# A change to a kernel

A Trainium2 kernel in raw Bass. Each change is traced through the code before it is run; then its result is given, and at the end why.

## The inputs

From the reference program:

~~~python
kernel_name = 'mk_hybrid_d4_jaxref_r8_c849c6'
~~~

The reference program's inputs, by name, type and shape:

~~~text
L0_attn_a_x: float32 [2, 1024, 128]
L0_attn_a_Wq: float32 [128, 128]
L0_attn_a_bq: float32 [128]
L0_attn_a_Wk: float32 [128, 128]
L0_attn_a_bk: float32 [128]
L0_attn_a_Wv: float32 [128, 128]
L0_attn_a_bv: float32 [128]
L0_attn_a_Wo: float32 [128, 128]
L0_attn_a_bo: float32 [128]
L0_attn_b_Wq: float32 [128, 128]
L0_attn_b_Wk: float32 [128, 32]
L0_attn_b_Wv: float32 [128, 32]
L0_attn_b_Wo: float32 [128, 128]
L0_ffn_w1: float32 [128, 512]
L0_ffn_b1: float32 [512]
L0_ffn_w2: float32 [512, 128]
L0_ffn_b2: float32 [128]
L1_attn_a_ln1_w: float32 [128]
L1_attn_a_ln1_b: float32 [128]
L1_attn_a_conv_w: float32 [128, 1, 4]
L1_attn_a_conv_b: float32 [128]
L1_attn_a_qk_w: float32 [128, 128]
L1_attn_a_v_w: float32 [128, 128]
L1_attn_a_g_w: float32 [128, 128]
L1_attn_a_g_b: float32 [128]
L1_attn_a_o_w: float32 [128, 128]
L1_attn_a_onorm_w: float32 [128]
L1_attn_a_onorm_b: float32 [128]
L1_attn_a_gamma_attn: float32 [16, 1, 1]
L1_attn_a_ln2_w: float32 [128]
L1_attn_a_ln2_b: float32 [128]
L1_attn_a_gate_w: float32 [512, 128]
L1_attn_a_up_w: float32 [512, 128]
L1_attn_a_down_w: float32 [128, 512]
L1_attn_a_gamma1: float32 [128]
L1_attn_a_gamma2: float32 [128]
L1_attn_b_Wq: float32 [128, 128]
L1_attn_b_bq: float32 [128]
L1_attn_b_Wk: float32 [128, 128]
L1_attn_b_bk: float32 [128]
L1_attn_b_Wv: float32 [128, 128]
L1_attn_b_bv: float32 [128]
L1_attn_b_Wo: float32 [128, 128]
L1_attn_b_bo: float32 [128]
L1_ffn_wqkv: float32 [2, 128, 1536]
L1_ffn_q_scale: float32 [2, 64]
L1_ffn_k_scale: float32 [2, 64]
L1_ffn_wo: float32 [2, 512, 128]
L1_ffn_ln_g: float32 [2, 128]
L1_ffn_ln_b: float32 [2, 128]
L1_ffn_w1: float32 [2, 128, 682]
L1_ffn_b1: float32 [2, 682]
L1_ffn_w2: float32 [2, 341, 128]
L1_ffn_b2: float32 [2, 128]
L2_attn_a_Wq: float32 [128, 128]
L2_attn_a_bq: float32 [128]
L2_attn_a_Wk: float32 [128, 128]
L2_attn_a_bk: float32 [128]
L2_attn_a_Wv: float32 [128, 128]
L2_attn_a_bv: float32 [128]
L2_attn_a_Wo: float32 [128, 128]
L2_attn_a_bo: float32 [128]
L2_attn_b_ln_g: float32 [128]
L2_attn_b_ln_b: float32 [128]
L2_attn_b_sq_w: float32 [128, 128]
L2_attn_b_sq_b: float32 [128]
L2_attn_b_srw_w: float32 [128, 128]
L2_attn_b_srw_b: float32 [128]
L2_attn_b_res_scale: float32 [1]
L2_attn_b_in_proj_w: float32 [128, 512]
L2_attn_b_conv_w: float32 [256, 4]
L2_attn_b_conv_b: float32 [256]
L2_attn_b_x_proj_w: float32 [256, 40]
L2_attn_b_dt_w: float32 [8, 256]
L2_attn_b_dt_b: float32 [256]
L2_attn_b_A_log: float32 [256, 16]
L2_attn_b_D: float32 [256]
L2_attn_b_out_proj_w: float32 [256, 128]
L2_ffn_W_fc: float32 [512, 128]
L2_ffn_ln_w: float32 [512]
L2_ffn_ln_b: float32 [512]
L2_ffn_W_proj: float32 [128, 512]
L3_attn_a_Wq: float32 [8, 128, 128]
L3_attn_a_bq: float32 [8, 128]
L3_attn_a_Wk: float32 [8, 128, 128]
L3_attn_a_bk: float32 [8, 128]
L3_attn_a_Wv: float32 [8, 128, 128]
L3_attn_a_bv: float32 [8, 128]
L3_attn_a_Wo: float32 [8, 128, 128]
L3_attn_a_bo: float32 [8, 128]
L3_attn_a_g1: float32 [8, 128]
L3_attn_a_be1: float32 [8, 128]
L3_attn_a_g2: float32 [8, 128]
L3_attn_a_be2: float32 [8, 128]
L3_attn_a_W1: float32 [8, 128, 512]
L3_attn_a_c1: float32 [8, 512]
L3_attn_a_W2: float32 [8, 512, 128]
L3_attn_a_c2: float32 [8, 128]
L3_attn_a_gf: float32 [128]
L3_attn_a_bef: float32 [128]
L3_attn_b_theta_log: float32 [64]
L3_attn_b_nu_log: float32 [64]
L3_attn_b_gamma_log: float32 [64]
L3_attn_b_B_re: float32 [64, 128]
L3_attn_b_B_im: float32 [64, 128]
L3_attn_b_C_re: float32 [128, 64]
L3_attn_b_C_im: float32 [128, 64]
L3_attn_b_D: float32 [128]
L3_ffn_ln1_scale: float32 [128]
L3_ffn_ln1_shift: float32 [128]
L3_ffn_wq: float32 [128, 128]
L3_ffn_wk: float32 [128, 128]
L3_ffn_wv: float32 [128, 128]
L3_ffn_wo: float32 [128, 128]
L3_ffn_bo: float32 [128]
L3_ffn_ln2_scale: float32 [128]
L3_ffn_ln2_shift: float32 [128]
L3_ffn_gate_w: float32 [128, 8]
L3_ffn_w1: float32 [8, 128, 256]
L3_ffn_w2: float32 [8, 128, 256]
L3_ffn_w3: float32 [8, 256, 128]
~~~

## The kernel

This version passes the check below. Parts that the changes do not touch are left out, as marked.

~~~python
import numpy as np
import concourse.bass as bass
from concourse import mybir
# ... lines 4 to 9 stand in the diff
PLAN = ["L0a", "L0f", "L0b", "L0f", "L1a", "L1f0", "L1f1", "L1b", "L1f0", "L1f1", "L2a", "L2f", "L2m", "L2f",
        "L3a0", "L3a1", "L3a2", "L3a3", "L3a4", "L3a5", "L3a6", "L3a7", "L3f", "L3l", "L3f"]
HID = 341
# ... lines 13 to 17 left out
def const_arrays():
    eye = np.eye(128, dtype=np.float32)
    blk = lambda n: np.kron(np.eye(128 // n), np.ones((n, n))).astype(np.float32)
# ... lines 21 to 23 left out
    blkc = lambda n: np.kron(np.eye(128 // n), np.ones((n, 1))).astype(np.float32)
    sgn = np.ones((128, 1), np.float32)
    sgn[64:] = -1
    return [("C", eye - np.float32(1 / 128)), ("AVG", np.full((128, 128), 1 / 128, np.float32)),
            ("ONE", np.ones((128, 128), np.float32)), ("I", eye), ("BLK8", blk(8)), ("BLK8C", blkc(8)), ("BLK64C", blkc(64)),
            ("MHALF", np.full((128, 64), -0.5, np.float32)),
            ("TRI", tri.reshape(128, 64)), ("E", np.full((128, 1), np.e, np.float32)), ("SGN", sgn), ("ZERO", np.zeros((128, 1), np.float32)), ("EPS6", np.full((128, 1), 1e-6, np.float32))]
def three(a):
    out = np.zeros((128, a.shape[1]), np.float32)
    out[:3 * len(a)] = np.concatenate([a, a, a])
    return out
def half_arrays():
# ... lines 36 to 38 left out
    band = np.where(own, c % 64 <= i % 64, c % 64 >= i % 64)
    k = np.arange(128)[None, :]
    pad = np.zeros((128, 4096), np.float32)
# ... lines 42 to 48 stand in the diff
    cos, sin = np.cos(ang).T, np.sin(ang).T
    sg = np.where(np.arange(128) % 2 == 0, -1.0, 1.0)[:, None]
    cq, sq = np.repeat(cos, 2, axis=0), np.repeat(sin, 2, axis=0) * sg
# ... lines 52 to 185 left out
    at, where = 0, {}
# ... lines 187 to 197 left out
        self.flags, self.name, self.line, self.at = flags, name, None, {}
    def up(self, key=None, by=1):
        self.line = self.flags.line_of(self.name)
        self.line[1] += by
        self.at[key] = self.newest()
        return (self.line[0], by)
    def also(self, key):
        self.at[key] = self.newest()
    def on(self, key):
        return (None, 0) if COUNTING[0] else self.at[key]
    def newest(self):
        return (self.line[0], self.line[1])
COUNTING = [True]
LINES = ("w_in0", "w_in1", "qk_in0", "qk_in1", "qk_in2", "x_in", "consts_in", "out_done")
class Flags:
    def __init__(self, nc, ctx):
        self.nc, self.ctx, self.all, self.lines, self.engine = nc, ctx, {}, {}, None
# ... lines 215 to 218 left out
    def line_of(self, name):
        called = name if name in LINES else name.split("_")[0] + "_" + self.engine
        if called not in self.lines:
            self.lines[called] = [self.ctx.enter_context(self.nc.semaphore(called)), 0]
# ... lines 223 to 234 left out
    def wait_ge(self, sem, value):
        if self.seen.get(id(sem), 0) < value:
            self.seen[id(sem)] = value
            self.e.wait_ge(sem, value)
def deal(places, items):
    return {item: places[n % len(places)] for n, item in enumerate(items)}
# ... lines 241 to 245 left out
def attention_order(causal):
# ... lines 247 to 249 left out
    wide = lambda p: (min(512, 128 * (p[1] + 1) - p[3]) if causal else 512) + 90
# ... lines 251 to 253 left out
    for n, (k, qc, kti, nk) in enumerate(units):
# ... lines 255 to 281 left out
    rest = [x[0] for x in waiting]
    for z, x in enumerate(list(waiting)):
        waiting[z] = (x[0] - max(rest) + 4,) + x[1:]
    for h in range(halves):
# ... lines 286 to 288 left out
        if p2 and u:
            put("back", 0, u - 1)
# ... lines 291 to 298 left out
    put("back", 0, len(units) - 1)
# ... lines 300 to 306 left out
def program(nc, plan, wall, half, pad, xin, out):
    where, _ = places(plan)
    ctx = ExitStack()
    with ctx:
        def sb(name, n):
            return ctx.enter_context(nc.sbuf_tensor(name, [128, n], F32))
        SLOT = max(where[s][1] for s in plan)
        X = sb("X", 2048)
# ... lines 315 to 321 stand in the diff
        MBT = ctx.enter_context(nc.sbuf_tensor("MBT", [128, 1024], BF16))
        SV = sb("SV", 6 * 64)
        PS = ctx.enter_context(nc.psum_tensor("PS", [128, 4096], F32))
        F = Flags(nc, ctx)
# ... lines 326 to 328 left out
        free = {}
        order = {causal: attention_order(causal) for causal in (False, True)}
        units_of = {causal: attention_units(causal) for causal in (False, True)}
        def bank(k, n=512):
            return PS[:, 512 * k:512 * k + n]
        def slot(k, n=512):
            return TP[:, 512 * k:512 * k + n]
        def big(k, n=1):
            return AR[:, 2048 * k:2048 * (k + n)]
        def C(name):
# ... lines 339 to 345 stand in the diff
            names = where[plan[s]][2]
            return lambda n: WS[s % 2][:, names[n][0]:names[n][0] + names[n][1]]
        def x_ready(s, c):
# ... lines 349 to 353 left out
        def mm(e, o, *pairs):
            for n, (l, r) in enumerate(pairs):
                t = e.matmul(o, l, r, start=(n == 0), stop=(n == len(pairs) - 1))
            return t
        def stt(e, o, a, s, b, f1, f2):
            return e.scalar_tensor_tensor(out=o, in0=a, scalar=s, in1=b, op0=f1, op1=f2)
        def copy(e, o, i):
            return e.activation(o, i, ACT.Copy, scale=1.0)
        def ln_pe(e, w, k, src, ready, chunks, A, B, sq=(0, 1, 2, 3)):
            for c in chunks:
# ... lines 364 to 366 left out
                for i in range(4):
                    t = e.transpose(bank(A[c])[:, ts_(i)], src[:, ts_(4 * c + i)], C("I"))
# ... lines 369 to 372 left out
            for c in chunks:
                w.wait_ge(*F.ln_normal.on((k, c)))
                w.wait_ge(*free[B[c]])
                for i in range(4):
                    t = e.transpose(bank(B[c])[:, ts_(i)], slot_of(sq[c])[:, ts_(i)], C("I"))
                t.then_inc(*F.ln_back.up((k, c)))
                free[B[c]] = F.ln_out.on((k, c))
        def ln_stats(c):
            sums = LNS[:, 36 * c:36 * c + 24].rearrange("p (i n) -> p i n", i=4)
            mean = LNS[:, 36 * c + 24:36 * c + 32].rearrange("p (i n) -> p i n", i=4)
            return sums, mean, LNS[:, 36 * c + 32:36 * c + 36], SV[:, 4 * c:4 * c + 4]
        def ln_act(e, w, k, dst, chunks, A, B, g=None, b=None, sq=(0, 1, 2, 3)):
            def outward(c):
                w.wait_ge(*F.ln_back.on((k, c)))
                if g is None:
                    copy(e, dst[:, cs(c)], bank(B[c])).then_inc(*F.ln_out.up((k, c)))
# ... lines 389 to 416 left out
        def ln_pool(e, w, k, chunks):
            for c in chunks:
# ... lines 419 to 423 left out
                e.tensor_tensor(rstd, rstd, C("MHALF")[:, 0:4], ALU.pow).then_inc(*F.pool_step.up())
# ... lines 425 to 439 left out
        def parts3(e, w, parts, f, rest):
            e.tensor_copy(parts[0], f).then_inc(*F.dve_step.up())
            w.wait_ge(*F.dve_step.newest())
            e.tensor_tensor(rest, f, parts[0], ALU.subtract).then_inc(*F.dve_step.up())
            w.wait_ge(*F.dve_step.newest())
# ... lines 445 to 462 stand in the diff
            w.wait_ge(*F.dve_step.newest())
            e.tensor_tensor(u, u, v, ALU.mult).then_inc(*F.dve_step.up())
            w.wait_ge(*F.dve_step.newest())
            e.tensor_scalar(u, u, -0.5, 1.5, ALU.mult, ALU.add).then_inc(*F.dve_step.up())
            w.wait_ge(*F.dve_step.newest())
            e.tensor_tensor(v, u, y, ALU.mult).then_inc(*F.rsqrt_root.up(k))
        def rsqrt_act(e, w, k, v, y):
            e.activation(y, v, ACT.Ln, bias=0.0, scale=1.0).then_inc(*F.act_step.up())
            w.wait_ge(*F.act_step.newest())
            e.activation(y, y, ACT.Exp, bias=0.0, scale=-0.5).then_inc(*F.rsqrt_guess.up(k))
# ... lines 473 to 489 left out
        def la_pe(e, w, k, n, ready, W, chunks, banks, own, ones, added):
# ... lines 491 to 495 left out
            mm(e, bank(at["bias"], 256), (C("ONE")[0:1, :], W("bkv")[0:1, :])).then_inc(*F.la_bias.up((k, z)))
# ... lines 497 to 514 left out
            w.wait_ge(*F.la_ones.on(ones))
# ... lines 516 to 536 left out
            for c in chunks:
# ... lines 538 to 540 left out
                turned(e, bank(b), slot_of(rows[c])).then_inc(*F.la_turned.up((k, c)))
            yield
            for c in chunks:
                b = at["turn", c]
                w.wait_ge(*F.la_rows.on((k, c)))
                mm(e, bank(b), (H["EXP8"], turned_rows(slot_of(rows[c])))).then_inc(*F.la_wide.up((k, c)))
# ... lines 547 to 555 left out
        def slot_of(k):
            return slot(k) if k < 8 else AR[:, 20480 + 512 * (k - 8):20992 + 512 * (k - 8)]
# ... lines 558 to 560 left out
        def la_act(e, w, k, W, chunks, banks, own):
# ... lines 562 to 565 left out
            copy(e, la_bkv(chunks), bank(at["bias"], 256)).then_inc(*F.la_bias_copied.up((k, z)))
            for n, i in enumerate(pairs):
# ... lines 568 to 582 left out
            for d in bs:
                w.wait_ge(*F.la_kvm.on((k, d)))
                copy(e, SM[:, d:d + 1], bank(at["m", d])[:, 128:129]).then_inc(*F.la_col.up((k, d)))
            yield
            for c in chunks:
                w.wait_ge(*F.la_num.on((k, c)))
                copy(e, slot_of(num[c]), bank(at["num", c])).then_inc(*F.la_num_copied.up((k, c)))
            yield
            for c in chunks:
                w.wait_ge(*F.la_turned.on((k, c)))
                copy(e, turned_rows(slot_of(rows[c])), bank(at["turn", c])[0:48, :]).then_inc(*F.la_rows.up((k, c)))
# ... lines 594 to 596 left out
        def la_dve(e, w, k, W, chunks, banks, own, add):
# ... lines 598 to 602 left out
            for i in pairs:
# ... lines 604 to 610 left out
                stt(e, kk[:, 128 * i:128 * i + 256], slot_of(x[i])[:, 0:256], 1.0, slot_of(f[i])[:, 0:256],
# ... lines 612 to 614 left out
            for c in chunks:
                w.wait_ge(*F.la_q_relu.on((k, c)))
                stt(e, q[:, cs(c)], slot_of(qe[c]), 1.0, slot_of(qr[c]), ALU.min, ALU.add).then_inc(*F.la_phi.up((k, c)))
            yield
            for d in bs:
                w.wait_ge(*F.la_m.on((k, d)))
                e.tensor_tensor(KVM[:, ts_(d)], bank(at["m", d], 128), C("BLK8"), ALU.mult).then_inc(*F.la_kvm.up((k, d)))
                w.wait_ge(*F.la_col.on((k, d)))
                e.tensor_scalar(KSM[:, 16 * d:16 * d + 16], C("BLK8C"), SM[:, d:d + 1], None, ALU.mult).then_inc(*F.la_ks.up((k, d)))
            yield
            for c in chunks:
                v = SV[:, 64 + 64 * c:128 + 64 * c]
# ... lines 627 to 631 left out
                stacked(e, w, v, slot_of(rows[c])).then_inc(*F.la_parts.up((k, c)))
# ... lines 633 to 690 left out
        def add_x(s, b):
            def add(e, w, c, p):
                if b is None:
                    e.tensor_tensor(X[:, cs(c)], p, X[:, cs(c)], ALU.add).then_inc(*x_done[c].up(s))
                else:
                    stt(e, X[:, cs(c)], p, b, X[:, cs(c)], ALU.add, ALU.add).then_inc(*x_done[c].up(s))
# ... lines 697 to 732 left out
        def split_dve(e, w, k, n, parts, c, f, bias):
            rest = slot(5 + n % 3)
# ... lines 735 to 737 left out
            stt(e, rest, f, bias, parts[0][:, cs(c)], ALU.add, ALU.subtract).then_inc(*F.split_rest.up((k, n)))
            w.wait_ge(*F.split_rest.on((k, n)))
            e.tensor_copy(parts[1][:, cs(c)], rest).then_inc(*F.split_middle.up((k, n)))
        def split_pool(e, w, k, n, parts, c):
            w.wait_ge(*F.split_middle.on((k, n)))
            e.tensor_tensor(parts[2][:, cs(c)], slot(5 + n % 3), parts[1][:, cs(c)], ALU.subtract).then_inc(*F.split_low.up((k, n)))
        def pads_sp(e, w, s):
            for c in ALL:
                w.wait_ge(*x_ready(s - 1, c))
            for z in range(3):
                for g in range(2):
                    e.dma_start(Q5[z][64 * g:64 * g + 3, :, :], pad[3:6, 0:2048]).then_inc(*qk_in[z].up(("pad", s, g, 0), 16))
                    e.dma_start(K5[z][64 * g:64 * g + 3, :, :], pad[0:3, 0:2048]).then_inc(*qk_in[z].up(("pad", s, g, 1), 16))
        def fetch_sp(e, w, s, k):
            z, b, a = k % 3, k // 4, k % 4
            if k >= 3:
                w.wait_ge(*F.at_score.on((s, "end", k - 3)))
                for g in range(2):
                    e.dma_start(Q5[z][64 * g:64 * g + 3, :, :], pad[3:6, 0:2048]).then_inc(*qk_in[z].up(("pad", s, k, g), 16))
# ... lines 757 to 762 left out
        def attention_pe(e, w, s, V, vhead, causal, wo, added):
            units = units_of[causal]
            for kind, n, *args in order[causal]:
                if kind == "max":
# ... lines 767 to 778 left out
                    if diag:
                        for g in range(2):
                            e.matmul(bank(ring(n + g))[:, m - 128:m], H["I"], H["LOWQ"], start=False, stop=True).then_inc(
# ... lines 782 to 856 left out
        def attention_act(e, w, s, scale, causal):
            units = units_of[causal]
            for kind, n, *args in order[causal]:
# ... lines 860 to 882 left out
                if kind == "turn":
                    c = args[0]
                    w.wait_ge(*F.at_turned.on((s, c)))
                    copy(e, ATTT[:, cs(c)], bank(ring(n))).then_inc(*F.at_out.up((s, c)))
# ... lines 887 to 946 left out
        def project_v_act(e, w, s, V, heads, banks):
            w.wait_ge(*F.v_ones.on(s))
            for i in range(0, 16, 2):
                dst = V[:, i, 0:9 * heads].rearrange("p (h d) -> p h d", d=9)[:, :, 0:8]
                w.wait_ge(*F.v_mm.on((s, i)))
                copy(e, dst, bank(banks[i % len(banks)], 8 * heads).rearrange("p (h d) -> p h d", d=8)).then_inc(*F.v_act.up((s, i)))
# ... lines 953 to 1063 left out
        def glu_pe(e, w, k, n, ready, gate, up, down, m_all, banks, added):
            at, h = glu_places(m_all, banks)
            for c in range(5):
# ... lines 1067 to 1077 left out
                if c >= 1:
# ... lines 1079 to 1081 left out
                    mm(e, bank(b), *[(down[:, ts_(m)], slot(h[c - 1, m])) for m in range(m_all)]).then_inc(*F.glu_down.up((k, c - 1)))
                    free[b] = added(c - 1)
                yield
        def glu_act(e, w, k, f, bias, m_all, banks):
            at, h = glu_places(m_all, banks)
            for c in ALL:
                for m in range(m_all):
# ... lines 1089 to 1092 left out
                    if bias is None:
                        e.activation(slot(h[c, m]), bank(at["gate", c, m]), f).then_inc(*F.glu_bent.up((k, c, m)))
                    else:
                        e.activation(slot(h[c, m]), bank(at["gate", c, m]), f, bias=bias[:, m:m + 1]).then_inc(*F.glu_bent.up((k, c, m)))
                yield
        def glu_dve(e, w, k, bias, m_all, banks, add):
            at, h = glu_places(m_all, banks)
            for c in range(5):
                if c < 4:
                    for m in range(m_all):
                        hh, p = slot(h[c, m]), bank(at["up", c, m])
# ... lines 1104 to 1107 left out
                        else:
                            stt(e, hh, p, bias[:, m:m + 1], hh, ALU.add, ALU.mult).then_inc(*F.glu_h.up((k, c, m)))
# ... lines 1110 to 1113 left out
        def l1a_pe(e, w, s, W):
# ... lines 1115 to 1125 left out
            for c in ALL:
                w.wait_ge(*F.conv_k_squared.on((s, c)))
                w.wait_ge(*free[c])
                for i in range(4):
                    t = mm(e, bank(c)[:, 16 * i:16 * i + 16], (slot(c)[:, ts_(i)], C("BLK8C")))
# ... lines 1131 to 1136 left out
            for c in ALL:
                w.wait_ge(*F.conv_parts.on((s, c)))
                w.wait_ge(*free[c])
                turned(e, bank(c), slot(4 + c)).then_inc(*F.conv_turned.up((s, c)))
            for c in ALL:
                w.wait_ge(*F.conv_rows.on((s, c)))
                mm(e, bank(c), (H["EXP8"], turned_rows(slot(4 + c)))).then_inc(*F.conv_wide.up((s, c)))
# ... lines 1144 to 1152 left out
        def l1a_act(e, w, s, W):
            n, xc, v, g, h = big(0), big(3), big(6), big(7), big(11)
            drain(ln_act(e, w, (s, 1), h, ALL, LA, LB, W("ln1_w"), W("ln1_b")))
            for c in (1, 3):
                w.wait_ge(*F.ln_out.on(((s, 1), c)))
                copy(e, HP[:, c // 2, 515:1027], h[:, cs(c)]).then_inc(*F.conv_in_act.up((s, c)))
            w.wait_ge(*F.conv_zero.on(s))
            for c in ALL:
                w.wait_ge(*F.conv_qk.on((s, c)))
                e.activation(slot(c), bank(c), ACT.Square).then_inc(*F.conv_k_squared.up((s, c)))
                copy(e, KPAD[:, c // 2, 1 + 512 * (c % 2):513 + 512 * (c % 2)], bank(c)).then_inc(*F.conv_k.up((s, c)))
# ... lines 1164 to 1167 left out
            rsqrt_act(e, w, s, SM[:, 0:256], slot(0, 256))
            for c in ALL:
                w.wait_ge(*F.conv_v.on((s, c)))
                copy(e, v[:, cs(c)], bank(4 + c)).then_inc(*F.conv_v_copied.up((s, c)))
            for c in ALL:
                w.wait_ge(*F.conv_turned.on((s, c)))
                copy(e, turned_rows(slot(4 + c)), bank(c)[0:48, :]).then_inc(*F.conv_rows.up((s, c)))
            for c in ALL:
                w.wait_ge(*F.conv_o.on((s, c)))
                copy(e, xc[:, cs(c)], bank(4 + c)).then_inc(*F.conv_o_copied.up((s, c)))
# ... lines 1178 to 1180 left out
        def l1a_dve(e, w, s, W):
# ... lines 1182 to 1184 left out
            e.tensor_tensor_scan(dec[:, 1:1024], W("gam").to_broadcast([128, 1023]), C("ZERO").to_broadcast([128, 1023]), 1.0,
# ... lines 1186 to 1195 left out
            for b in range(2):
# ... lines 1197 to 1200 left out
                for j in range(3):
                    w.wait_ge(*F.dve_step.newest())
                    t = stt(e, o, HP[:, b, j:j + 1024], W("cw")[:, j:j + 1], o, ALU.mult, ALU.add)
# ... lines 1204 to 1207 left out
            rsqrt_dve(e, w, s, SM[:, 0:256], slot(0, 256), slot(1, 256))
            w.wait_ge(*F.rsqrt_root.on(s))
            for c in ALL:
                stacked(e, w, SM[:, 64 * c:64 * c + 64], slot(4 + c)).then_inc(*F.conv_parts.up((s, c)))
# ... lines 1212 to 1216 left out
            for b in range(2):
# ... lines 1218 to 1230 left out
                e.tensor_tensor_scan(v[:, t_], C("ONE")[:, 0:1].to_broadcast([128, 1024]), s1[:, t_], 0.0, ALU.mult, ALU.add).then_inc(*F.dve_step.up())
# ... lines 1232 to 1237 left out
            for c in ALL:
                w.wait_ge(*F.ln_out.on(((s, 2), c)))
                stt(e, x1[:, cs(c)], h[:, cs(c)], W("gamma1"), n[:, cs(c)], ALU.mult, ALU.add).then_inc(*F.conv_x1.up((s, c)))
            drain(ln_dve(e, w, (s, 3), ALL, LA))
            def add(e, w, c, p):
                stt(e, x1[:, cs(c)], p, W("gamma2"), x1[:, cs(c)], ALU.mult, ALU.add).then_inc(*F.conv_x2.up((s, c)))
# ... lines 1244 to 1267 left out
        PW = [big(9)[:, 256 * i:256 * i + 256].rearrange("p (g t) -> p g t", g=2) for i in range(4)]
        PTR = [big(9)[:, 1024 + 256 * i:1280 + 256 * i].rearrange("p (g t) -> p g t", g=2) for i in range(3)]
        PARTS = [AR[:, 22528 + 512 * i:23040 + 512 * i] for i in range(2)]
        OB = AR[:, 23552:25600].rearrange("p (r t) -> p r t", r=4)
# ... lines 1272 to 1307 stand in the diff
            return deal((5, 6, 7), items)
        def unit(u):
            c, n = u // 16, u % 16
            return c, n // 4, n % 4
        def shift_act(e, w, k, src, ready, c):
            w.wait_ge(*ready(c))
            copy(e, big(1)[0:64, cs(c)], src[0:64, cs(c)]).then_inc(*F.half_copied.up((k, c)))
        def shift_dve(e, w, k, src, ready, c):
            h, first = big(1), 512 * c + (1 if c % 2 == 0 else 0)
# ... lines 1317 to 1319 left out
            e.tensor_copy(h[64:128, first:512 * c + 512], src[64:128, first - 1:512 * c + 511]).then_inc(*F.half_shifted.up((k, c)))
# ... lines 1321 to 1325 left out
        def l1f_pe(e, w, s, W):
            h, at = big(1), l1f_banks()
            shifted = lambda c: [F.half_copied.on(((s, 1), c)), F.half_shifted.on(((s, 1), c))]
            norm = {c: ln_pe(e, w, (s, 1), h, shifted, [c], {c: 4}, {c: 4}, {c: 12 + (c + 1) % 2}) for c in ALL}
# ... lines 1330 to 1334 left out
            def dense(items):
                for x in items:
                    name, c, j = x
                    if name in ("a", "b"):
                        r, z = ITEMS[j]
# ... lines 1340 to 1346 left out
                            t.then_inc(*F.head_mm_turned.up((s, c, j)))
                            free[k] = F.head_sin.on((s, c, j))
                        else:
# ... lines 1350 to 1363 stand in the diff
                        mm(e, bank(k), (h[:, ts_(4 * c + j)], W("v"))).then_inc(*F.head_v.up((s, c, j)))
                        free[k] = F.head_v_copied.on((s, c, j))
                    if name == "turn":
# ... lines 1367 to 1379 stand in the diff
                    if name == "ln":
                        next(norm[c])
                    if name == "back":
                        drain(norm[c])
            def scores(u, g):
# ... lines 1385 to 1387 left out
                e.matmul(sv[:, g, :], H["I"], H["BAND0" if top else "BAND"], start=True, stop=False)
# ... lines 1389 to 1404 left out
            for u in SLOTS:
                first, second = l1f_dense(u)
                if 0 <= u < 64:
                    c, r, i = unit(u)
                    if i == 0 and r == 0:
                        w.wait_ge(*F.head_k.on((s, c, 3)))
                        w.wait_ge(*F.head_sum.on((s, c, 7)))
# ... lines 1412 to 1434 left out
                dense(first)
                if 0 <= u - 2 < 64:
# ... lines 1437 to 1439 left out
                    for g in range(2):
                        t = e.transpose(pv[:, g, :], pw[:, g, :], C("I"))
                    t.then_inc(*F.win_turned.up((s, u - 2)))
                dense(second)
# ... lines 1444 to 1447 left out
            next(norm[3])
            next(glu)
            drain(norm[3])
            drain(glu)
        def l1f_act(e, w, s, W):
            h, x1, at = big(1), big(10), l1f_banks()
            norm = {c: ln_act(e, w, (s, 1), h, [c], {c: 4}, {c: 4}, W("lg"), W("lb"), {c: 12 + (c + 1) % 2}) for c in ALL}
            added = lambda c: F.win_x1.on((s, c))
            for c in ALL:
                shift_act(e, w, (s, 0), big(0), l1f_x(s), c)
            for u in SLOTS:
                first, second = l1f_dense(u)
# ... lines 1460 to 1466 stand in the diff
                    for g in range(2):
                        t = e.activation(pw[:, g, :], sv[:, g, :], ACT.Exp, bias=nm[:, 2 + g:3 + g], scale=rq[:, g:g + 1], accum_out=nm[:, 4 + g:5 + g])
                    t.then_inc(*F.win_exp.up((s, u)))
                if 0 <= u - 3 < 64 and u % 4 == 2:
# ... lines 1471 to 1474 left out
                    copy(e, OB[:, r, :], bank(3)).then_inc(*F.win_o.up((s, c, r)))
                for x in first + second:
                    name, c, j = x
                    if name == "a":
                        if 8 * c + j >= 4:
                            w.wait_ge(*F.head_norm.on((s, c, j - 4) if j >= 4 else (s, c - 1, j + 4)))
                        w.wait_ge(*F.head_mm.on((s, c, j)))
                        e.activation(slot(j % 4), bank(at[x]), ACT.Square).then_inc(*F.head_squared.up((s, c, j)))
                    if name == "v":
                        w.wait_ge(*F.head_v.on((s, c, j)))
                        if c >= 2 and j == 3:
                            w.wait_ge(*F.head_tail.on((s, c - 1 if c % 2 == 0 else c - 2)))
# ... lines 1487 to 1502 stand in the diff
            glu = glu_act(e, w, s, ACT.Gelu, W("b1")[:, 3:6], 3, GLU7)
            next(norm[3])
            next(glu)
            next(norm[3])
            next(glu)
            drain(norm[3])
            drain(glu)
        def l1f_dve(e, w, s, W):
            x, h, x1, at = big(0), big(1), big(10), l1f_banks()
            norm = {c: ln_dve(e, w, (s, 1), [c], {c: 4}) for c in ALL}
# ... lines 1513 to 1516 left out
                w.wait_ge(*F.win_wo.on((s, c)))
                e.tensor_tensor(x1[:, cs(c)], bank(k), x[:, cs(c)], ALU.add).then_inc(*F.win_x1.up((s, c)))
                shift_dve(e, w, (s, 1), x1, added, c)
# ... lines 1520 to 1527 stand in the diff
                if 0 <= u - 1 < 64:
                    nm = NM[(u - 1) % 8]
                    w.wait_ge(*F.win_exp.on((s, u - 1)))
                    e.reciprocal(nm[:, 4:6], nm[:, 4:6]).then_inc(*F.win_recip.up((s, u - 1)))
                first, second = l1f_dense(u - 1) if u > -16 else ([], [])
                for x_ in first + second:
                    name, c, j = x_
                    if name in ("a", "b"):
                        r, z = ITEMS[j]
                        _, _, s1, s2, tc, tsn, dst = PROJ[z]
                        pos = cs(c % 2)
                        if name == "a":
                            w.wait_ge(*F.head_squared.on((s, c, j)))
                            stt(e, dst[:, r, c % 2, :], bank(at[x_]), W(s1), W(tc)[:, pos], ALU.mult, ALU.mult).then_inc(*F.head_cos.up((s, c, j)))
                        else:
                            if 8 * c + j >= 4:
# ... lines 1544 to 1567 stand in the diff
                    w.wait_ge(*F.win_turned.on((s, u - 2)))
                    e.tensor_copy(PTR[(u - 2) % 3], TURNED).then_inc(*F.win_pt.up((s, u - 2)))
            x1_add(3, 5)
            def add(e, w, c, p):
                stt(e, x[:, cs(c)], p, W("b2"), x1[:, cs(c)], ALU.add, ALU.add).then_inc(*F.geglu_x.up((s, c)))
            glu = glu_dve(e, w, s, W("b1")[:, 0:3], 3, GLU7, add)
            next(glu)
            next(norm[3])
            drain(glu)
        def l1f_pool(e, w, s, W):
            for u in SLOTS:
                if 0 <= u - 1 < 64:
                    nm, pw = NM[(u - 1) % 8], PW[(u - 1) % 4]
                    w.wait_ge(*F.win_recip.on((s, u - 1)))
                    e.tensor_tensor(pw, pw, nm[:, 4:6].unsqueeze(2).to_broadcast([128, 2, 128]), ALU.mult).then_inc(*F.win_p.up((s, u - 1)))
                first, second = l1f_dense(u - 1) if u > -16 else ([], [])
                for name, c, j in second:
                    if name == "b":
                        r, z = ITEMS[j]
                        d = PROJ[z][6][:, r, c % 2, :]
                        w.wait_ge(*F.head_sin.on((s, c, j)))
                        e.tensor_tensor(d, d, slot(4 + j % 4), ALU.add).then_inc(*F.head_sum.up((s, c, j)))
# ... lines 1590 to 1604 left out
        PROB = [AR[:, 4 * 2048 + 1024 * i:4 * 2048 + 1024 * i + 1024] for i in range(3)]
# ... lines 1606 to 1608 left out
        def l2a_pe(e, w, s, W):
            n, q, kk = big(0), big(1), big(2)
            for side, wn in enumerate(("wq", "wk")):
# ... lines 1612 to 1617 left out
            for i in range(16):
                k = LATE[i % 8]
                w.wait_ge(*free[k])
                mm(e, bank(k, 128), (n[:, ts_(i)], W("wv")), (C("ONE")[0:1, :], W("bv")[0:1, :])).then_inc(*F.one_v.up((s, i)))
                free[k] = F.one_v_copied.on((s, i))
            w.wait_ge(*F.one_v_copied.on((s, 15)))
            for u in range(len(ROWS) + 2):
                if u < len(ROWS):
# ... lines 1626 to 1634 left out
                    e.matmul(sc[:, wide - 128:wide], H["I"], H["LOWQ"], start=False, stop=True).then_inc(*F.one_score.up((s, u)))
                    free[ks] = free[ks + 1] = F.one_exp.on((s, u))
                if 1 <= u <= len(ROWS):
# ... lines 1638 to 1641 left out
                    for z in range(i + 1):
                        t = e.transpose(PS[:, 2048 + 128 * z:2176 + 128 * z], PROB[(u - 1) % 3][:, ts_(z)], C("I"))
# ... lines 1644 to 1653 left out
        def l2a_act(e, w, s, W):
            n, q, kk = big(0), big(1), big(2)
            for side, (bn, dst) in enumerate((("bq", q), ("bk", kk))):
# ... lines 1657 to 1659 left out
            for i in range(16):
                w.wait_ge(*F.one_v.on((s, i)))
                copy(e, VL[:, i, :], bank(LATE[i % 8], 128)).then_inc(*F.one_v_copied.up((s, i)))
            sc = float(np.float32(128.0) ** np.float32(-0.5))
            for u in range(len(ROWS) + 2):
# ... lines 1665 to 1672 left out
                if 1 <= u <= len(ROWS):
# ... lines 1674 to 1677 left out
                    copy(e, PROBT[(u - 1) % 2][:, 0:wide], PS[:, 2048:2048 + wide]).then_inc(*F.one_pt.up((s, u - 1)))
                if u >= 2:
                    b, i = ROWS[u - 2]
                    w.wait_ge(*F.one_pv.on((s, u - 2)))
                    copy(e, n[:, ts_(8 * b + i)], bank(6 + u % 2, 128)).then_inc(*F.one_out.up((s, u - 2)))
        def l2a_dve(e, w, s, W):
            sc = float(np.float32(128.0) ** np.float32(-0.5))
            for u, (b, i) in enumerate(ROWS):
                ks, wide = 2 * (u % 2), 128 * (i + 1)
                nm, nb, sm, pr = SM[:, 40 + u:41 + u], SM[:, 60 + u:61 + u], SM[:, 80 + u:81 + u], PROB[u % 3]
                w.wait_ge(*F.one_score.on((s, u)))
                e.tensor_reduce(nm, PS[:, 512 * ks:512 * ks + wide], AX.X, ALU.max, negate=True).then_inc(*F.dve_step.up())
                w.wait_ge(*F.dve_step.newest())
                e.tensor_scalar(nb, nm, sc, None, ALU.mult).then_inc(*F.one_bias.up((s, u)))
# ... lines 1692 to 1712 left out
        def l2f_pe(e, w, s, W):
            n, at = big(0), l2f_banks()
            for z in range(2):
# ... lines 1716 to 1718 left out
                mm(e, bank(k, 1), (C("ONE"), absmean_at(z)[0])).then_inc(*F.ternary_total.up((s, z)))
                free[k] = F.ternary_mean.on((s, z))
            for c, step in l2f_skew():
# ... lines 1722 to 1731 left out
                if step == 1:
                    w.wait_ge(*F.wide_gelu.on((s, c, 3)))
                    w.wait_ge(*free[k])
                    mm(e, bank(k), *[(C("AVG"), HM[:, m, cs(c)]) for m in range(4)]).then_inc(*F.wide_mean.up((s, c)))
# ... lines 1736 to 1758 left out
        def l2f_act(e, w, s, W):
            at = l2f_banks()
            for c, step in l2f_skew():
# ... lines 1762 to 1765 left out
                if step == 1:
                    w.wait_ge(*F.wide_mean.on((s, c)))
                    e.activation(mean_slot(c), bank(at[1, c]), ACT.Copy, scale=0.25).then_inc(*F.wide_mean_copied.up((s, c)))
                    for m in range(4):
# ... lines 1770 to 1772 left out
                        e.activation(slot(4 * (c % 2) + m), HM[:, m, cs(c)], ACT.Square).then_inc(*F.wide_squared.up((s, c, m)))
# ... lines 1774 to 1777 left out
        def l2f_dve(e, w, s, W):
            at = l2f_banks()
            for z, name in enumerate(("wf", "wp")):
# ... lines 1781 to 1790 left out
                e.tensor_scalar(slot(6 + z), W(name), ng, None, ALU.is_lt).then_inc(*F.dve_step.up())
                w.wait_ge(*F.dve_step.newest())
                e.tensor_tensor(WQ[name], slot(4 + z), slot(6 + z), ALU.subtract).then_inc(*F.ternary.up((s, z)))
            for c, step in l2f_skew():
# ... lines 1795 to 1798 left out
                if step == 2:
                    w.wait_ge(*F.wide_variance.on((s, c)))
                    e.tensor_scalar(SV[:, 16 + 4 * c:20 + 4 * c], bank(at[2, c], 4), 0.25, 1e-5, ALU.mult, ALU.add).then_inc(*F.wide_eps.up((s, c)))
                if step == 3:
                    w.wait_ge(*F.wide_spread.on((s, c)))
                    for m in range(4):
# ... lines 1805 to 1807 left out
                        stt(e, hm, hm, W("w")[:, m:m + 1], bank(at[3, c]), ALU.mult, ALU.mult).then_inc(*F.wide_scaled.up((s, c, m)))
# ... lines 1809 to 1811 left out
        def l2f_pool(e, w, s, W):
            for c, step in l2f_skew():
# ... lines 1814 to 1817 left out
                if step == 2:
                    w.wait_ge(*F.wide_eps.on((s, c)))
                    v = SV[:, 16 + 4 * c:20 + 4 * c]
                    e.tensor_tensor(v, v, C("MHALF")[:, 0:4], ALU.pow).then_inc(*F.wide_rstd.up((s, c)))
# ... lines 1822 to 1910 left out
        def l2m_act(e, w, s, W):
# ... lines 1912 to 1914 left out
            for c in ALL:
                for d in range(4):
                    p = bank((4 * c + d) % 8)
                    w.wait_ge(*F.ssm_in.on((s, c, d)))
                    if d < 2:
                        copy(e, UP[:, d, c // 2, 3 + 512 * (c % 2):515 + 512 * (c % 2)], p).then_inc(*F.ssm_in_copied.up((s, c, d)))
# ... lines 1921 to 1927 left out
            for c in ALL:
                q1 = slot(2)[0:32, 256 * (c % 2):256 * (c % 2) + 256].bitcast(BF16)
                w.wait_ge(*F.ssm_dt.on((s, c)))
                copy(e, DTB[:, cs(c)], bank(4 * (c % 2))[0:8, :]).then_inc(*F.ssm_dt_copied.up((s, c)))
                w.wait_ge(*F.ssm_bc.on((s, c)))
                copy(e, BC[0:32, cs(c)], bank(4 * (c % 2) + 1)[0:32, :]).then_inc(*F.ssm_bc_high.up((s, c)))
                w.wait_ge(*F.ssm_bc_rest.on((s, c)))
                copy(e, q1, slot(c % 2)[0:32, :]).then_inc(*F.ssm_q1.up((s, c)))
                w.wait_ge(*F.ssm_q1.on((s, c)))
                copy(e, BC[32:64, cs(c)], q1).then_inc(*F.ssm_bc_mid.up((s, c)))
# ... lines 1938 to 1966 left out
        def l2m_dve(e, w, s, W):
# ... lines 1968 to 1985 left out
            for c in ALL:
                rest = slot(c % 2)[0:32, :]
# ... lines 1988 to 2472 left out
def kernel(**inputs):
# ... lines 2474 to 2483 left out
    consts, pad = half_arrays()
    half = np.concatenate([a for _, a in consts], 1).astype(ml_dtypes.bfloat16)
    pad = pad[0:6].astype(ml_dtypes.bfloat16)
# ... lines 2487 to 2490 left out
    ap = nc.dram_tensor("pad", pad.shape, BF16, kind="ExternalInput").ap()
# ... lines 2492 to 2496 left out
~~~

## The check

Each version is built for the chip and then run in the instruction-level simulator with its race detector on. The run must end, and the outputs must be finite and agree with the reference within bounds. A version can fail by a data race, a semaphore race, a deadlock, NaN or inf, wrong values, a read of memory that it has not written, or a refusal by the build. The simulator fills memory that was never written with NaN and refuses most reads of bytes that still belong to an earlier tile.

## Change 1, to the kernel above

~~~diff
--- before.py
+++ after.py
@@ -4,6 +4,7 @@
 from contextlib import ExitStack
 F32 = mybir.dt.float32
 BF16 = mybir.dt.bfloat16
+I32 = mybir.dt.int32
 ACT = mybir.ActivationFunctionType
 ALU = mybir.AluOpType
 AX = mybir.AxisListType
@@ -42,7 +43,7 @@
     pad[0:3] = 1
     return [("I", np.eye(128)), ("LOWQ", np.where(k <= i, 0, NEG)), ("LOWK", np.where(i <= k, 0, NEG)),
             ("BAND", np.where(band, 0, NEG)), ("BAND0", np.where(band & (own | (i >= 64)), 0, NEG)), ("EXP8", three(np.kron(np.eye(16), np.ones((1, 8))))),
-            ("EXP64", three(np.kron(np.eye(16), np.ones((1, 64))))), ("J8", three(np.eye(8))), ("J32", three(np.eye(32)))], pad
+            ("EXP64", three(np.kron(np.eye(8), np.ones((1, 64))))), ("J8", three(np.eye(8))), ("J32", three(np.eye(32)))], pad
 def rope_tables():
     inv = (np.float32(1.0) / np.float32(10000.0) ** (np.arange(0, 128, 2, dtype=np.float32) / np.float32(128))).astype(np.float32)
     ang = (np.arange(1024, dtype=np.float32)[:, None] * inv[None, :]).astype(np.float32).astype(np.float64)
@@ -315,7 +316,7 @@
         CS = sb("CS", where["CST"][1])
         WS = [sb("WS0", SLOT), sb("WS1", SLOT)]
         AR = sb("AR", 12 * 2048 + 1024)
-        H16 = ctx.enter_context(nc.sbuf_tensor("H16", [128, 1832], BF16))
+        H16 = ctx.enter_context(nc.sbuf_tensor("H16", [128, 1320], BF16))
         TP = sb("TP", 8 * 512)
         SM = sb("SM", 384)
         LNS = sb("LNS", 144)
@@ -339,7 +340,7 @@
             o, n = where["CST"][2][name]
             return CS[:, o:o + n]
         H = {"I": H16[:, 0:128], "LOWQ": H16[:, 128:256], "LOWK": H16[:, 256:384], "BAND": H16[:, 384:512], "BAND0": H16[:, 512:640],
-             "EXP8": H16[0:48, 640:768], "EXP64": H16[0:48, 768:1792], "J8": H16[0:24, 1792:1800], "J32": H16[0:96, 1800:1832]}
+             "EXP8": H16[0:48, 640:768], "EXP64": H16[0:24, 768:1280], "J8": H16[0:24, 1280:1288], "J32": H16[0:96, 1288:1320]}
         cs = lambda c: slice(512 * c, 512 * c + 512)
         ts_ = lambda t: slice(128 * t, 128 * t + 128)
         def weights(s):
@@ -445,18 +446,31 @@
             e.tensor_copy(parts[1], rest).then_inc(*F.dve_step.up())
             w.wait_ge(*F.dve_step.newest())
             return e.tensor_tensor(parts[2], rest, parts[1], ALU.subtract)
-        def thirds(f):
-            return f[:, 0:96].bitcast(BF16).rearrange("p (i n) -> p i n", i=4)
-        def stacked(e, w, v, f):
-            split = thirds(f)
-            rest = f[:, 352:416].rearrange("p (i n) -> p i n", i=4)
-            return parts3(e, w, [split[:, :, 16 * z:16 * z + 16] for z in range(3)], v.rearrange("p (i n) -> p i n", i=4), rest)
-        def turned(e, p, f):
+        def thirds(f, n=16):
+            return f[:, 0:6 * n].bitcast(BF16).rearrange("p (i n) -> p i n", i=4)
+        def stacked(e, w, v, f, n=16):
+            split = thirds(f, n)
+            rest = f[:, 352:352 + 4 * n].rearrange("p (i n) -> p i n", i=4)
+            return parts3(e, w, [split[:, :, n * z:n * z + n] for z in range(3)], v.rearrange("p (i n) -> p i n", i=4), rest)
+        def turned(e, p, f, n=16):
             for i in range(4):
-                t = mm(e, p[0:48, ts_(i)], (thirds(f)[:, i, :], H["I"]))
+                t = mm(e, p[0:3 * n, ts_(i)], (thirds(f, n)[:, i, :], H["I"]))
             return t
-        def turned_rows(f):
-            return f[0:48, 96:352].bitcast(BF16)
+        def turned_rows(f, n=16):
+            return f[0:3 * n, 96:352].bitcast(BF16)
+        def rsqrt(e, w, v, y, u):
+            w.wait_ge(*F.dve_step.newest())
+            e.tensor_scalar(y.bitcast(I32), v.bitcast(I32), -0.5, 1597463007.0, ALU.mult, ALU.add).then_inc(*F.dve_step.up())
+            for n in range(3):
+                w.wait_ge(*F.dve_step.newest())
+                e.tensor_tensor(u, y, y, ALU.mult).then_inc(*F.dve_step.up())
+                w.wait_ge(*F.dve_step.newest())
+                stt(e, u, u, -0.5, v, ALU.mult, ALU.mult).then_inc(*F.dve_step.up())
+                w.wait_ge(*F.dve_step.newest())
+                t = stt(e, v if n == 2 else y, u, 1.5, y, ALU.add, ALU.mult)
+                if n < 2:
+                    t.then_inc(*F.dve_step.up())
+            return t
         def rsqrt_dve(e, w, k, v, y, u):
             w.wait_ge(*F.rsqrt_guess.on(k))
             e.tensor_tensor(u, y, y, ALU.mult).then_inc(*F.dve_step.up())
@@ -1272,36 +1286,35 @@
         RN = SM[:, 128:256]
         NM = [SM[:, 8 + 8 * i:14 + 8 * i] for i in range(8)]
         PROJ = [("q", "qs", "sq", "sqs", "tqc", "tqs", QH), ("k", "ks", "sk", "sks", "tkc", "tks", KH)]
-        ITEMS = [(r, z) for r in range(4) for z in range(2)]
+        ITEMS = [(r, z) for z in (1, 0) for r in range(4)]
         SLOTS = range(-16, 67)
         GLU7 = [6, 7, 5, 0, 1, 2, 3]
         def l1f_dense(slot_):
             c, n = slot_ // 16 + 1, slot_ % 16
             first, second = [], []
             if c < 4:
-                if n < 8:
-                    first += [("a", c, n)]
-                    second += [("norm", c, n - 1)] if n else []
-                    second += [("b", c, n)]
-                if n == 8:
-                    second += [("norm", c, 7), ("v", c, 0)]
-                if n == 9:
-                    first += [("v", c, 1)]
-                    second += [("v", c, 2)]
-                if n == 10:
-                    first += [("v", c, 3)]
-                if n == 11:
+                keys, queries = {0: 0, 1: 1, 2: 2, 3: 3}, {5: 4, 6: 5, 10: 6, 11: 7}
+                for j in [x[n] for x in (keys, queries) if n in x]:
+                    first += [("a", c, j)]
+                    second += [("b", c, j)]
+                for j, at in enumerate((1, 2, 3, 4, 6, 7, 11, 12)):
+                    if n == at:
+                        second = [("norm", c, j)] + second
+                if n == 7:
                     first += [("turn", c, 0)]
-                if n in (12, 13):
-                    first += [("wide", c, 2 * n - 24)]
-                    second += [("wide", c, 2 * n - 23)]
+                    second += [("v", c, 0)]
+                if n in (8, 9):
+                    first += [("wide", c, 2 * n - 16)]
+                    second += [("wide", c, 2 * n - 15)]
+                if n >= 12 and n < 15:
+                    first += [("v", c, n - 11)]
             if 2 <= c <= 4:
                 if n == 4:
                     first += [("wo", c - 2, 0)]
-                if n == 11:
+                if n == 13:
                     second += [("ln", c - 2, 0)]
-                if n == 14:
-                    first += [("back", c - 2, 0)]
+            if 3 <= c <= 5 and n == 0:
+                first += [("back", c - 3, 0)]
             return first, second
         def l1f_banks():
             items = [x for u in SLOTS for part in l1f_dense(u) for x in part if x[0] not in ("norm", "ln", "back")]
@@ -1350,14 +1363,14 @@
                             t.then_inc(*F.head_mm.up((s, c, j)))
                             free[k] = F.head_cos.on((s, c, j))
                     if name == "norm":
-                        g = 4 * ITEMS[j][0] + 2 * ITEMS[j][1]
+                        g = 32 * ITEMS[j][1] + 2 * ITEMS[j][0]
                         w.wait_ge(*F.head_squared.on((s, c, j)))
                         if j == 0:
                             w.wait_ge(*free[4])
                         for i in range(4):
-                            t = mm(e, bank(4)[:, 16 * i + g:16 * i + g + 2], (slot(j % 4)[:, ts_(i)], C("BLK64C")))
+                            t = mm(e, bank(4)[:, 8 * i + g:8 * i + g + 2], (slot(j % 4)[:, ts_(i)], C("BLK64C")))
                         t.then_inc(*F.head_norm.up((s, c, j)))
-                        free[4] = F.head_norm_max.on((s, c))
+                        free[4] = F.head_norm_max.on((s, c, 0))
                     if name == "v":
                         k = at[x]
                         w.wait_ge(*free[k])
@@ -1367,13 +1380,13 @@
                         k = at[x]
                         w.wait_ge(*F.head_parts.on((s, c)))
                         w.wait_ge(*free[k])
-                        turned(e, bank(k), PARTS[c % 2]).then_inc(*F.head_turned.up((s, c)))
+                        turned(e, bank(k), PARTS[c % 2], 8).then_inc(*F.head_turned.up((s, c)))
                         free[k] = F.head_rows.on((s, c))
                     if name == "wide":
                         k = at[x]
                         w.wait_ge(*F.head_rows.on((s, c)))
                         w.wait_ge(*free[k])
-                        mm(e, bank(k), (H["EXP64"][:, 64 * (4 * j + 2):64 * (4 * j + 2) + 128], turned_rows(PARTS[c % 2]))).then_inc(*F.head_wide.up((s, c, j)))
+                        mm(e, bank(k), (H["EXP64"][:, ts_(j)], turned_rows(PARTS[c % 2], 8))).then_inc(*F.head_wide.up((s, c, j)))
                         free[k] = F.head_k.on((s, c, j))
                     if name == "wo":
                         wo(c, at[x])
@@ -1460,7 +1473,7 @@
                 if 0 <= u < 64:
                     c, r, i = unit(u)
                     nm, pw, sv = NM[u % 8], PW[u % 4], score_at(u)
-                    rq = RN[:, 64 * (c % 2) + 16 * i + 4 * r:64 * (c % 2) + 16 * i + 4 * r + 2]
+                    rq = RN[:, 64 * (c % 2) + 8 * i + 2 * r:64 * (c % 2) + 8 * i + 2 * r + 2]
                     w.wait_ge(*F.win_bias.on((s, u)))
                     if u >= 4:
                         w.wait_ge(*F.win_turned.on((s, u - 4)))
@@ -1487,16 +1500,13 @@
                         copy(e, VH[:, 4 * (c % 2) + j, :], bank(at[x])).then_inc(*F.head_v_copied.up((s, c, j)))
                     if name == "turn":
                         w.wait_ge(*F.head_turned.on((s, c)))
-                        copy(e, turned_rows(PARTS[c % 2]), bank(at[x])[0:48, :]).then_inc(*F.head_rows.up((s, c)))
+                        copy(e, turned_rows(PARTS[c % 2], 8), bank(at[x])[0:24, :]).then_inc(*F.head_rows.up((s, c)))
                     if name == "back":
                         drain(norm[c])
                 c, n = u // 16 + 1, u % 16
-                if c < 4 and n == 9:
-                    w.wait_ge(*F.head_norm_max.on((s, c)))
-                    rsqrt_act(e, w, (s, c), RN[:, 64 * (c % 2):64 * (c % 2) + 64], SV[:, 64:128])
                 if 2 <= c <= 4 and n == 5:
                     shift_act(e, w, (s, 1), x1, added, c - 2)
-                if 2 <= c <= 4 and n == 13:
+                if 2 <= c <= 4 and n == 15:
                     next(norm[c - 2])
                     next(norm[c - 2])
             shift_act(e, w, (s, 1), x1, added, 3)
@@ -1520,8 +1530,9 @@
             for u in SLOTS:
                 if 0 <= u < 64:
                     c, r, i = unit(u)
-                    nm, rq = NM[u % 8], RN[:, 64 * (c % 2) + 16 * i + 4 * r:64 * (c % 2) + 16 * i + 4 * r + 2]
+                    nm, rq = NM[u % 8], RN[:, 64 * (c % 2) + 8 * i + 2 * r:64 * (c % 2) + 8 * i + 2 * r + 2]
                     w.wait_ge(*F.win_score.on((s, u)))
+                    w.wait_ge(*F.head_root.on((s, c, 0)))
                     e.tensor_reduce(nm[:, 0:2], score_at(u), AX.X, ALU.max, negate=True).then_inc(*F.dve_step.up())
                     w.wait_ge(*F.dve_step.newest())
                     e.tensor_tensor(nm[:, 2:4], nm[:, 0:2], rq, ALU.mult).then_inc(*F.win_bias.up((s, u)))
@@ -1544,24 +1555,26 @@
                                 w.wait_ge(*F.head_sum.on((s, c, j - 4) if j >= 4 else (s, c - 1, j + 4)))
                             w.wait_ge(*F.head_mm_turned.on((s, c, j)))
                             stt(e, slot(4 + j % 4), bank(at[x_]), W(s2), W(tsn)[:, pos], ALU.mult, ALU.mult).then_inc(*F.head_sin.up((s, c, j)))
-                    if name == "norm" and j == 7:
-                        w.wait_ge(*F.head_norm.on((s, c, 7)))
-                        e.tensor_scalar(RN[:, 64 * (c % 2):64 * (c % 2) + 64], bank(4, 64), 1e-24, None, ALU.max).then_inc(*F.head_norm_max.up((s, c)))
+                    if name == "norm" and j in (3, 7):
+                        z = ITEMS[j][1]
+                        rn = RN[:, 64 * (c % 2) + 32 * z:64 * (c % 2) + 32 * z + 32]
+                        w.wait_ge(*F.head_norm.on((s, c, j)))
+                        e.tensor_scalar(rn, bank(4)[:, 32 * z:32 * z + 32], 1e-24, None, ALU.max).then_inc(*F.head_norm_max.up((s, c, z)))
+                        w.wait_ge(*F.head_norm_max.on((s, c, z)))
+                        rsqrt(e, w, rn, SV[:, 64:96], SV[:, 96:128]).then_inc(*F.head_root.up((s, c, z)))
                     if name == "wide":
                         d = KH[:, j, c % 2, :]
                         w.wait_ge(*F.head_wide.on((s, c, j)))
-                        w.wait_ge(*F.head_sum.on((s, c, 2 * j + 1)))
+                        w.wait_ge(*F.head_sum.on((s, c, j)))
                         e.tensor_tensor(d, d, bank(at[x_]), ALU.mult).then_inc(*F.head_k.up((s, c, j)))
                     if name == "wo":
                         x1_add(c, at[x_])
                     if name == "ln":
                         next(norm[c])
                 c, n = u // 16 + 1, u % 16
-                if c < 4 and n == 10:
-                    rn = RN[:, 64 * (c % 2):64 * (c % 2) + 64]
-                    rsqrt_dve(e, w, (s, c), rn, SV[:, 64:128], SV[:, 128:192])
-                    w.wait_ge(*F.rsqrt_root.on((s, c)))
-                    stacked(e, w, rn, PARTS[c % 2]).then_inc(*F.head_parts.up((s, c)))
+                if c < 4 and n == 6:
+                    w.wait_ge(*F.head_root.on((s, c, 1)))
+                    stacked(e, w, RN[:, 64 * (c % 2) + 32:64 * (c % 2) + 64], PARTS[c % 2], 8).then_inc(*F.head_parts.up((s, c)))
                 if 0 <= u - 2 < 64:
                     if u >= 5:
                         w.wait_ge(*F.win_pv.on((s, u - 5)))
~~~

### Trace

**Step 1. Hunks in order.**
- `I32` is added.
- `EXP64` becomes `three(np.kron(np.eye(8), ...))`, 24 rows by 512 columns. `H16` shrinks from 1832 to 1320 columns and the `H` offsets move.
- `thirds`, `stacked`, `turned` and `turned_rows` take `n=16`. A new `rsqrt` runs wholly on the Vector engine.
- `ITEMS` becomes keys first (z=1 for j 0..3), then queries (z=0 for j 4..7). `l1f_dense` is rescheduled.
- Norm columns in PSUM bank 4 become `8*i+g` with `g = 32*z + 2*r`. `free[4]` becomes `head_norm_max.on((s, c, 0))`.
- `turn` and `wide` use 24 rows. `rq` becomes `8*i + 2*r`.
- ACT loses `rsqrt_act`, and its LN steps move to n==15.
- DVE waits on `head_root`, reads bank 4 at j 3 and at j 7, runs `rsqrt`, and calls `stacked` at n==6.

**Step 2. H16 widths.** Five 128-wide arrays, EXP8 at 128, EXP64 at 512, J8 at 8 and J32 at 32 sum to 1320. EXP64 sits at 768:1280, J8 at 1280:1288, J32 at 1288:1320. All agree. Another user of EXP64 in the left-out lines cannot be seen.

**Step 3. The 24-row path.** For n=8, `f[:, 0:48]` bitcast gives 96 bf16 values, which is 4 by 24. `rest` is `f[:, 352:384]`. `turned` writes `p[0:24, ts_(i)]`, and ACT copies `[0:24, :]` into `f[0:24, 96:352]`, 512 bf16 values. Is the head right? A row is 2r+g inside a z half, and kron columns 64*(2r+g) put pair r at `ts_(r)`. `wide` carries j=r, and `head_sum.on((s, c, j))` with j=r is the key item of that r. Shapes and indices match.

**Step 4. `rsqrt`.** The first operation takes the int32 bits times -0.5 plus 1597463007. The Vector engine page of the Trainium skill says integers are converted to fp32 and are exact only below 2^24, so the guess loses its low bits, which Newton absorbs. The result stays below 2^31. Each pass is u=y², u=-0.5·u·v, y=(u+1.5)·y, which is correct. An initial error of a few percent falls below fp32 noise after three passes. At v=1e-24, y is about 1e12 and u about 1e24, both finite. Every read follows a wait on `dve_step`, and the last operation increments `head_root`. Reuse of the `SV[:, 64:128]` scratch by the next call comes after a wait on `head_norm_max`, which shares the `head_dve` line with the earlier `head_root`. The values are sound.

**Step 5. RN use.** z=0 occupies 0:32 of a 64 half, and `rq` reads `8*i+2*r`, matching the norm columns. For u=0, `head_root (s,0,0)` is raised in DVE slot u=-3 (norm 7 lies in dense(-4)), so it precedes. For c=2, z=0 is rewritten at u=29, after `win_exp` of unit 15 was awaited. Closed.

**Step 6. Schedule, first trips.** For c=0, n is u+16. Items run a0 b0, a1 b1, a2 b2, a3 b3 (n 0..3), a4 b4 (n 5), a5 b5 (n 6), turn and v0 (7), wides (8, 9), a6 b6 (10), a7 b7 (11), then v1 to v3. Norms come at 1, 2, 3, 4, 6, 7, 11, 12. a4 reuses slot 0 after norm 0, and a7 reuses slot 3 after norm 3. Turn at n 7 needs `head_parts` from DVE slot n 6, which needs norm 3 (DVE slot n 5). w3 waits for w0, freed in DVE slot n 9 after the scores of that slot. No cycle appears.

**Step 7. LN and back.** LN goes in at n 13, after norm 7 at n 12, ACT advances at n 15, and back comes at n 0 of the next group. Then norm 0 at n 1 waits `free[4]`, which the back part set to `ln_out`. u=64 gives c=5, n=0, so back 2 is reached. Closed.

**Step 8. Bank 4, read half way.** DVE now executes `e.tensor_scalar(rn, bank(4)[:, 32 * z:32 * z + 32], ...)` after norm 3, while PE still has norms 4 to 7 to write into bank 4. What makes norm 4 wait for that read? The PE code has only `w.wait_ge(*F.head_squared.on((s, c, j)))` and, `if j == 0:`, `w.wait_ge(*free[4])`. For j=4 the second does not run. Nothing on PE names `head_norm_max (s, c, 1)`.

**Step 9. Indirect order at c=0 (u=-10, norm 4).** PE work before it:
- a5 takes the bank used three items before, by b3, freed by `head_sin (s,0,3)`. DVE issues that before its norm 3 read.
- `head_squared (s,0,4)` comes from ACT, which waited `head_norm (s,0,0)` and `head_mm (s,0,4)`. a4 and b4 took banks from b2 and a3, freed earlier still.
- b5, whose bank a4 frees after the norm read in DVE order, stands after norm 4, because the norm is put in front of `second`.
- Unit transposes and scores need u at or above 0, so they give no edge here.

Lines 1340 to 1346 are left out; the printed waits give no order.

**Step 10. The unordered pair.** PE writes bank 4 columns 0..31 in all quadrants while DVE may be reading columns 32..63. The columns are disjoint, so the data do not overlap. The PSUM page of the Trainium skill states, however, that a TensorE write and a VectorE read on one bank and quadrant collide even at disjoint columns, and that guarding must go by bank. The old code read bank 4 only after norm 7, with the next write guarded by `free[4]`. For later c, waits on `win_pt` may order the pair, but those lines are left out.

**Step 11. Remaining places.** The j=7 read is followed on PE by LN and norm 0, guarded by `free[4]`. `rsqrt_act` is gone, and its `rsqrt_guess` wait went with `rsqrt_dve` here. The old keys are overwritten earlier in a group. Which engine raises `head_tail` is not shown, so this stays open without a finding.

**Step 12. Weighing.** Arithmetic, shapes and slot order hold. The fault in hand is the Vector engine's mid-group read of bank 4 against PE's norm 4 at c=0, with no semaphore between them. The forecast is a bank conflict reported as a data race; what remains doubtful is whether the detector judges by bank or only by overlapping bytes.

Verdict before the run: it fails with a data race (chance of passing: 36 in 100).

### Result

The version failed with a data race.

~~~text
PsumBankConflict: PSUM bank conflict (core 0): PE WRITE(PS) and the earlier DVE READ(PS) both use PSUM bank 4, partitions 0-31, and nothing orders them: the earlier instruction is DVE instruction #1081 and engine PE is only synchronized with DVE instructions through #1080.
Prior Instruction I-33745 : DVE TensorScalarPtr wait:S[head_pe]>=12 out=[dt.float32@SM_set+160:[[384, 128], [1, 32]]] in=[dt.float32@PS_set+2080:[[4096, 128], [1, 32]], 0.000000000000000000000001] op0=AluOpType.max reverse0=False op1=AluOpType.bypass reverse1=False apply_transpose=False is_tensor_scalar_addr=False is_scalar_tensor_tensor=False is_tensor_tensor_scan=False negate_second_output=False  update:S[head_dve]++1
Current Instruction I-4495 :  PE Matmult wait:S[head_act]>=5 out=[dt.float32@PS_set+2048:[[4096, 128], [1, 2]]] in=[dt.float32@CS_set+656:[[790, 128], [1, 2]], dt.float32@TP_set:[[4096, 128], [1, 128]]] start_tensor_calc=True stop_tensor_calc=True tile_size=(128, 128) tile_position=(0, 0) 
~~~

## Trying a fix

Steps 8 to 10 found this. `PS_set+2080` is the Vector engine's read of columns 32 to 63, DVE #1081, raising `head_norm_max (s, c, 1)`; `PS_set+2048` is PE's norm 4. PE is synchronized only through #1080, so norm 4 must wait for that key.

~~~diff
--- before.py
+++ after.py
@@ -1365,4 +1365,6 @@
                     if name == "norm":
                         g = 32 * ITEMS[j][1] + 2 * ITEMS[j][0]
+                        if j == 4:
+                            w.wait_ge(*F.head_norm_max.on((s, c, 1)))
                         w.wait_ge(*F.head_squared.on((s, c, j)))
                         if j == 0:
~~~

Norm 4 now follows the key-half read in every chunk, and norms 5 to 7 follow it in queue order; `free[4]` guards the read after norm 7. The read stands in DVE slot n 5 and norm 4 in PE slot n 6, so no printed wait closes a cycle. No buffer grows. A second fault may remain hidden in the new schedule, likeliest around the left-out `head_tail` copy, since keys are now overwritten earlier. Chance of passing: 72 in 100.

The patched version passed the check.

The pass confirms that a wait at norm 4 for `head_norm_max (s, c, 1)` closes the reported conflict; the patched version was not run on a chip. It cures the fault. It gives up only the overlap of norm 4 with the mid-group read, which the bank forbids. The printed code shows no second place to mend. The forecast's risk around `head_tail` guessed at left-out lines, and no fault came from it.

## Why change 1 failed

The rule comes from the message and the PSUM page of the Trainium skill: a PE write and a DVE read of one bank and quadrant must be ordered even at disjoint columns.

Before the change, the single read came after norm 7, and `free[4]` guarded the next write: where that write was norm 0, through the printed wait at `j == 0`; where LN came first, through waits that are left out.

The fault would show on a chip if the two overlap: the page reports error 1004 and mostly wrong data for the reader.

The trace in hindsight. The forecast was right. Steps 8 to 10 decided it, and they hold.

The result settles the doubt in step 12: the detector judges by bank, since the columns are disjoint. It also settles that the left-out lines 1340 to 1346 gave no order for this pair.

Step 11 left `head_tail` open, and step 7 on LN's use of bank 4 rested partly on left-out waits. The patched version keeps the rest of that schedule and passes.

To carry over. When one read of a PSUM bank after a whole group is split into a mid-group read and a final one, check that the first matmul into that bank and its quadrants after each read is ordered behind that read, by its own wait or by an earlier one, even where the columns are disjoint.
